# A change to a kernel

A Trainium2 kernel in raw Bass. Each change is traced through the code before it is run; then its result is given, and at the end why.

## The inputs

From the reference program:

~~~python
kernel_name = 'mk_gnn_resnorm_d2_gnn_r8_6b0fd6'
~~~

The reference program's inputs, by name, type and shape:

~~~text
x: float32 [6250, 256]
src: int32 [106250]
dst: int32 [106250]
edge_type_500: int32 [106250]
edge_weight: float32 [106250]
L1_gnn_relation_emb: float32 [500, 256]
L1_gnn_msg_w: float32 [4, 64, 64]
L1_gnn_msg_b: float32 [4, 64]
L1_gnn_upd_w: float32 [4, 64, 64]
L1_gnn_upd_b: float32 [4, 64]
L1_gnn_gate_w: float32 [1, 256]
L1_gnn_gate_b: float32 [1]
~~~

## The kernel

This version passes the check below. Parts that the changes do not touch are left out, as marked.

~~~python
from contextlib import ExitStack
import concourse.bass as bass
from concourse import mybir
ALU = mybir.AluOpType
ACT = mybir.ActivationFunctionType
F32 = mybir.dt.float32
BF16 = mybir.dt.bfloat16
I32 = mybir.dt.int32
AX_X = mybir.AxisListType.X
ds = bass.ds
P = 128
UNROLL = 4
COPIES = UNROLL
def build_gnn(nc, x, src, dst, edge_type, edge_weight, rel, msg_w, msg_b, upd_w, upd_b, gate_w, gate_b, out):
    N, C = x.shape
    H = C // 2
    E = src.shape[0]
    R = rel.shape[0]
    NB = -(-N // P)
    NBX = NB + 1
    LAST = N - (NB - 1) * P
    ER = max(d for d in range(1, P + 1) if E % d == 0)
    EC = E // ER
    T = -(-((E + NB * (P - 1)) // P) // (2 * UNROLL)) * 2 * UNROLL
    G = T // UNROLL
    PAIRS = G // 2
    RT = max(d for d in range(1, P + 1) if R % d == 0)
    RK = R // RT
    W0 = H + 2
    W1 = C + 2
    ROWS = -(-(N + P) // P) * P
    EPS = 1e-5
    B4 = 4
    CB = C // B4
    NCUM = NBX + 3
    FB = 5
    assert EC % FB == 0 and C == 2 * P
    rec_dram = nc.dram_tensor("edge_records", [E + P, 4], F32).ap()
    sum_dram = [nc.dram_tensor(f"source_sums_{k}", [ROWS, W0], F32).ap() for k in range(COPIES)]
    h_dram = nc.dram_tensor("scaled_nodes", [NB * P, W1], F32).ap()
    r_dram = nc.dram_tensor("gated_relations", [R, W1], F32).ap()
    x_halves = x.rearrange("n (h c) -> (n h) c", h=2)
    with ExitStack() as ctx:
        def sb(name, shape, dt):
            return ctx.enter_context(nc.sbuf_tensor(name, shape, dt))
        def sem(name):
            return ctx.enter_context(nc.semaphore(name))
        bank = [ctx.enter_context(nc.psum_tensor(f"bank{k}", [P, 512], F32)) for k in range(8)]
        nodes = sb("nodes", [P, NBX * C], F32)
# ... lines 50 to 53 left out
        tile_block = sb("tile_block", [1, T], I32)
# ... lines 55 to 97 left out
        ring = sb("ring", [P, 2 * UNROLL * W1 * 2], F32)
        hg = [ring[:, q * UNROLL * W1:(q + 1) * UNROLL * W1] for q in range(2)]
        rg = [ring[:, (2 + q) * UNROLL * W1:(3 + q) * UNROLL * W1] for q in range(2)]
        xg = [ring[:, q * UNROLL * H:(q + 1) * UNROLL * H] for q in range(2)]
        combined = [ring[:, (2 * H + q * W0) * UNROLL:(2 * H + (q + 1) * W0) * UNROLL] for q in range(2)]
        same = ring[:, 2 * (H + W0) * UNROLL:(3 * H + 2 * W0) * UNROLL]
        same_earlier = ring[:, (3 * H + 2 * W0) * UNROLL:(4 * H + 2 * W0) * UNROLL]
        spread_sb = ring[:, (4 * H + 2 * W0) * UNROLL:(5 * H + 2 * W0) * UNROLL]
# ... lines 106 to 114 left out
        gather_idx = [sb(f"gather_idx{q}", [P, UNROLL], I32) for q in range(2)]
        type_idx = [sb(f"type_idx{q}", [P, UNROLL], I32) for q in range(2)]
        scatter_idx = [sb(f"scatter_idx{q}", [P, UNROLL], I32) for q in range(2)]
        product = [sb(f"product{q}", [P, UNROLL * W1], F32) for q in range(2)]
        assert RK <= UNROLL
        rel_sb, rel_out = product[0][:, 0:RK * C], product[1][:, 0:RK * W1]
        sums4 = [ring[:, q * COPIES * W0:(q + 1) * COPIES * W0] for q in range(2)]
        sums = sb("sums", [P, W0], F32)
        y_node = [sb(f"y_node{q}", [P, C], F32) for q in range(2)]
        deg_dst = sb("deg_dst", [P, NB], F32)
# ... lines 125 to 168 left out
        idx_ready = sem("idx_ready")
        x_gathered = [sem(f"x_gathered{q}") for q in range(2)]
        local_ready = sem("local_ready")
        onehot_ready = sem("onehot_ready")
        onehot_w_ready = sem("onehot_w_ready")
        not_neg_ready = sem("not_neg_ready")
        valid_ready = sem("valid_ready")
        src_rel_ready = sem("src_rel_ready")
        key_ready = sem("key_ready")
        keys_spread = sem("keys_spread")
        same_ready = sem("same_ready")
        same_earlier_ready = sem("same_earlier_ready")
        n_earlier_ready = sem("n_earlier_ready")
        degree_ready = sem("degree_ready")
        first_ready = sem("first_ready")
        scatter_idx_ready = sem("scatter_idx_ready")
        spread_done = sem("spread_done")
        spread_copied = sem("spread_copied")
        summed = sem("summed")
        acc0_added = sem("acc0_added")
        combined_done = sem("combined_done")
        combined_copied = sem("combined_copied")
        added = sem("added")
        sums_in = [sem(f"sums_in{q}") for q in range(2)]
        block_summed = sem("block_summed")
        deg_src_ready = sem("deg_src_ready")
        rdeg_ready = sem("rdeg_ready")
        y_ready = sem("y_ready")
        stats_ready = sem("stats_ready")
        var_ready = sem("var_ready")
        eps_added = sem("eps_added")
        roots_ready = sem("roots_ready")
        rroots_ready = sem("rroots_ready")
        x1_ready = sem("x1_ready")
        deg_dst_ready = sem("deg_dst_ready")
        root_dst_ready = sem("root_dst_ready")
        dst_scale_ready = sem("dst_scale_ready")
        h_built = sem("h_built")
        h_stored = [sem(f"h_stored{q}") for q in range(2)]
        acc1_zero = sem("acc1_zero")
        idx1_ready = sem("idx1_ready")
        rows_gathered = [sem(f"rows_gathered{q}") for q in range(2)]
        local1_ready = sem("local1_ready")
        onehot1_ready = sem("onehot1_ready")
# ... lines 213 to 230 left out
        out_stored = [sem(f"out_stored{q}") for q in range(2)]
        def tiles(ap, n):
            return ap.rearrange("p (s c) -> p s c", s=n)
        block = ctx.enter_context(nc.Block())
        @block.sync
        def _(sp):
            def as_rows(a):
                return a.rearrange("(p c) -> p c", p=ER)
            sp.dma_start(dst_i, as_rows(dst)).then_inc(edges_in, 16)
            sp.dma_start(src_i, as_rows(src)).then_inc(edges_in, 16)
            sp.dma_start(wgt_f, as_rows(edge_weight)).then_inc(edges_in, 16)
            sp.dma_start(typ_i, as_rows(edge_type)).then_inc(edges_in, 16)
            sp.dma_start(next_dst[0:ER - 1, :], as_rows(dst)[1:ER, 0:1], allow_slow_non_contiguous=True).then_inc(edges_in, 16)
            sp.dma_start(tiles(nodes[:, 0:(NB - 1) * C], NB - 1),
                         x[0:(NB - 1) * P, :].rearrange("(b p) c -> p b c", p=P)).then_inc(x_in, 16)
            sp.wait_ge(tail_zero, 1)
            sp.dma_start(nodes[0:LAST, (NB - 1) * C:NB * C], x[(NB - 1) * P:N, :]).then_inc(x_tail_in, 16)
            sp.wait_ge(acc0_zero, 1)
            for k in range(COPIES):
                sp.dma_start(sum_dram[k].rearrange("(p r) c -> p (r c)", p=P),
                             acc0[:, 0:ROWS // P * W0]).then_inc(zeroed, 16)
            sp.wait_ge(tables_ready, 1)
            sp.wait_ge(rec_ready, 1)
            with sp.Fori(0, PAIRS) as i:
                for s in range(2 * UNROLL):
                    off = sp.value_load(tile_offset[0:1, ds(i * (2 * UNROLL) + s, 1)], min_val=0, max_val=E)
                    sp.dma_start(records[:, ds(i * (8 * UNROLL) + 4 * s, 4)],
                                 rec_dram[ds(off, P), :]).then_inc(rec_in, 16)
                sp.wait_ge(rec_in, i * (32 * UNROLL) + 32 * UNROLL)
                sp.sem_inc(wait_holder, 1)
            sp.wait_ge(added, G * UNROLL * 16)
            def load_sums(b, q):
                for k in range(COPIES):
                    sp.dma_start(sums4[q][:, k * W0:(k + 1) * W0], sum_dram[k][ds(b * P, P), :]).then_inc(sums_in[q], 16)
            def store_h(b, q, n):
                sp.wait_ge(h_built, n + 2)
                sp.dma_start(h_dram[ds(b * P, P), :], h_rows[q]).then_inc(h_stored[q], 16)
            load_sums(0, 0)
            load_sums(1, 1)
            with sp.Fori(0, (NB - 1) // 2 - 1) as i:
                for q in range(2):
                    sp.wait_ge(block_summed, i * 2 + (q + 1))
                    load_sums(i * 2 + (q + 2), q)
                    store_h(i * 2 + q, q, i * 2 + (q + 1))
            sp.wait_ge(block_summed, NB - 2)
            load_sums(NB - 1, 0)
            store_h(NB - 3, 0, NB - 2)
            store_h(NB - 2, 1, NB - 1)
            store_h(NB - 1, 0, NB)
            def store_out(b, q, n, rows=P):
                sp.wait_ge(out_built, n)
                sp.dma_start(out[ds(b * P, rows), :], y_out[q][0:rows, :]).then_inc(out_stored[q], 16)
            with sp.Fori(0, (NB - 1) // 2) as i:
                for q in range(2):
                    store_out(i * 2 + q, q, i * 2 + (q + 1))
            store_out(NB - 1, 0, NB, LAST)
            sp.wait_ge(out_stored[0], 16 * ((NB + 1) // 2))
            sp.wait_ge(out_stored[1], 16 * (NB // 2))
        @block.gpsimd
        def _(pool):
# ... lines 291 to 298 left out
            pool.iota(iota_t, pattern=[[1, T]], base=0, channel_multiplier=0,
                      allow_small_or_imprecise_dtypes=True).then_inc(const_iota, 1)
            pool.memset(nodes[:, (NB - 1) * C:NBX * C], 0.0).then_inc(tail_zero, 1)
            pool.memset(pad_rec[:, 0:1], float(2 * NBX * P)).then_inc(const_iota, 1)
            pool.memset(pad_rec[:, 1:4], 0.0).then_inc(const_iota, 1)
# ... lines 304 to 307 left out
                           tiles(rel_out[0:RT, :], RK)).then_inc(rel_stored, 16)
            pool.wait_ge(rec_built, 4)
            pool.wait_ge(disorder_set, 1)
            unsorted = pool.value_load(disorder[0:1, 0:1], min_val=0, max_val=2 * E)
            with pool.If(unsorted < 1):
                pool.dma_start(rec_dram[0:E, :].rearrange("(p c) f -> p (c f)", p=ER), rec4).then_inc(rec_stored, 16)
                pool.wait_ge(rec_stored, 16)
            with pool.Else():
                pool.wait_ge(pos_ready, 1)
                with pool.Fori(0, EC // FB) as j:
                    pool.tensor_copy(fb_idx[0:ER, :], pos_i[:, ds(j * FB, FB)]).then_inc(fb_copied, 1)
                    pool.tensor_copy(fb_rec[0:ER, :], rec4[:, ds(j * (4 * FB), 4 * FB)]).then_inc(fb_copied, 1)
                    pool.wait_ge(fb_copied, j * 2 + 2)
                    pool.sem_inc(wait_holder, 1)
                    for s in range(FB):
                        pool.indirect_dma_start(rec_dram[0:E, :], bass.IndirectOffsetOnAxis(ap=fb_idx[0:ER, s:s + 1], axis=0),
                                                fb_rec[0:ER, 4 * s:4 * s + 4], None).then_inc(rec_stored, 16)
                    pool.wait_ge(rec_stored, j * (16 * FB) + 16 * FB)
                    pool.sem_inc(wait_holder, 1)
            pool.wait_ge(pad_stored, 16)
            pool.sem_inc(rec_ready, 1)
            def gathers(n, q):
                pool.wait_ge(idx_ready, n)
                pool.wait_ge(summed, n)
                pool.sem_inc(wait_holder, 1)
                for s in range(UNROLL):
                    pool.indirect_dma_start(xg[q][:, s * H:(s + 1) * H], None, x_halves,
                                            bass.IndirectOffsetOnAxis(ap=gather_idx[q][:, s:s + 1], axis=0)
                                            ).then_inc(x_gathered[q], 16)
            def scatters(n, q, first=False):
                pool.wait_ge(scatter_idx_ready, n)
                pool.wait_ge(degree_ready, n)
                pool.wait_ge(combined_copied, n)
                if not first:
                    pool.wait_ge(added, (n - 1) * (16 * UNROLL))
                pool.sem_inc(wait_holder, 1)
                for s in range(UNROLL):
                    pool.indirect_dma_start(sum_dram[s], bass.IndirectOffsetOnAxis(ap=scatter_idx[q][:, s:s + 1], axis=0),
                                            combined[q][:, s * W0:(s + 1) * W0], None,
                                            compute_op=ALU.add).then_inc(added, 16)
            gathers(1, 0)
            pool.wait_ge(zeroed, 16 * COPIES)
            gathers(2, 1)
            scatters(1, 0, first=True)
            with pool.Fori(1, PAIRS) as i:
                gathers(i * 2 + 1, 0)
                scatters(i * 2, 1)
                gathers(i * 2 + 2, 1)
                scatters(i * 2 + 1, 0)
            scatters(G, 1)
            pool.wait_ge(rel_stored, 16)
            pool.wait_ge(h_stored[0], 16 * ((NB + 1) // 2))
            pool.wait_ge(h_stored[1], 16 * (NB // 2))
            with pool.Fori(0, PAIRS) as i:
                for q in range(2):
                    n = i * 2 + (q + 1)
                    pool.wait_ge(idx1_ready, n)
                    pool.wait_ge(product_ready, n)
                    pool.sem_inc(wait_holder, 1)
                    for s in range(UNROLL):
                        pool.indirect_dma_start(hg[q][:, s * W1:(s + 1) * W1], None, h_dram,
                                                bass.IndirectOffsetOnAxis(ap=gather_idx[q][:, s:s + 1], axis=0)
                                                ).then_inc(rows_gathered[q], 16)
                        pool.indirect_dma_start(rg[q][:, s * W1:(s + 1) * W1], None, r_dram,
                                                bass.IndirectOffsetOnAxis(ap=type_idx[q][:, s:s + 1], axis=0)
                                                ).then_inc(rows_gathered[q], 16)
            def add_bias(b, q, n):
                pool.wait_ge(bias_added, n)
                pool.sem_inc(wait_holder, 1)
                pool.tensor_tensor(x_bias[q], nodes[:, ds(b * C, C)], upd_bias[:, :], ALU.add).then_inc(x_bias_ready, 1)
            pool.wait_ge(product_ready, G + 2)
            with pool.Fori(0, (NB - 1) // 2) as i:
# ... lines 380 to 383 left out
        def _(act):
            def blocks(w):
                return [[w[0], w[1], w[2], w[3]], [w[1], w[0], w[3], w[2]],
                        [w[2], w[3], w[0], w[1]], [w[3], w[2], w[1], w[0]]]
# ... lines 388 to 408 left out
            for k in range(2):
                act.wait_ge(prep_pe, 3 + k)
                act.copy(both_t[:, k * C:(k + 1) * C], bank[6 + k][:, 0:C]).then_inc(fold_ready, 1)
            act.wait_ge(prep_pe, 5)
            act.copy(msg_bias[:, :], bank[5][:, 0:C]).then_inc(fold_ready, 1)
            act.wait_ge(gate_lin, RK + 1)
            act.activation(gate[0:RT, :], gate_z[0:RT, :], ACT.Sigmoid, bias=gate_bb[0:RT, :]).then_inc(gate_ready, 1)
            def rec_col(i, q, f):
                return records[:, ds(i * (8 * UNROLL) + 4 * UNROLL * q, 4 * UNROLL)].rearrange(
                    "p (s f) -> p s f", f=4)[:, :, f]
            def indices(i, q, peel):
                act.wait_ge(rec_in, i * (32 * UNROLL) + 32 * UNROLL)
                if not peel:
                    act.wait_ge(x_gathered[q], i * (16 * UNROLL))
                act.activation(gather_idx[q][:, :], rec_col(i, q, 1), ACT.Copy, scale=2.0, bias=1.0).then_inc(idx_ready, 1)
            def copies(i, q, peel):
                n = i * 2 + (q + 1)
                act.wait_ge(spread_done, n)
                act.copy(spread_sb, bank[2][:, :]).then_inc(spread_copied, 1)
                act.wait_ge(combined_done, n)
                if not peel:
                    act.wait_ge(added, (n - 2) * (16 * UNROLL))
                act.copy(tiles(combined[q], UNROLL)[:, :, 0:H], tiles(bank[3][:, :], UNROLL)).then_inc(combined_copied, 1)
            indices(0, 0, True)
            indices(0, 1, True)
            copies(0, 0, True)
            indices(1, 0, False)
            copies(0, 1, True)
            with act.Fori(1, PAIRS - 1) as i:
                indices(i, 1, False)
                copies(i, 0, False)
                indices(i + 1, 0, False)
                copies(i, 1, False)
            indices(PAIRS - 1, 1, False)
            copies(PAIRS - 1, 0, False)
            copies(PAIRS - 1, 1, False)
            act.sem_inc(h_built, 2)
            act.wait_ge(rel_stored, 16)
            act.wait_ge(deg_dst_ready, 1)
            act.activation(root_dst[:, :], deg_dst[:, :], ACT.Sqrt).then_inc(root_dst_ready, 1)
            def node_roots(q, n):
                act.wait_ge(eps_added, n)
                act.activation(roots[q][:, :], under_root[q][:, :], ACT.Sqrt).then_inc(roots_ready, 1)
            def scaled_rows(b, q, n, i):
                act.wait_ge(x1_ready, n)
                if i is not None:
                    act.wait_ge(h_stored[q], i * 16)
                act.mul(h_rows[q][:, 0:C], nodes[:, ds(b * C, C)], rroots[q][:, 0:1])
                act.copy(h_rows[q][:, C:C + 2], rroots[q][:, :]).then_inc(h_built, 1)
            node_roots(0, 1)
            node_roots(1, 2)
            scaled_rows(0, 0, 1, None)
            node_roots(0, 3)
            scaled_rows(1, 1, 2, None)
            with act.Fori(1, (NB - 1) // 2) as i:
                for q in range(2):
# ... lines 465 to 467 left out
            def indices1(i, q, peel):
                if not peel:
                    act.wait_ge(rows_gathered[q], i * (32 * UNROLL))
                act.copy(gather_idx[q][:, :], rec_col(i, q, 1))
                act.copy(type_idx[q][:, :], rec_col(i, q, 3)).then_inc(idx1_ready, 1)
            for q in range(2):
                indices1(0, q, True)
            with act.Fori(1, PAIRS) as i:
                for q in range(2):
                    indices1(i, q, False)
            def stage(b, q):
                act.copy(staged[q][:, 0:C], nodes[:, ds(b * C, C)])
                act.copy(staged[q][:, C:2 * C], acc1[:, ds(b * W1, C)]).then_inc(staged_ready, 1)
            def copy_turned(q, n):
                act.wait_ge(turned_done, n)
                act.copy(turned[q][:, :], bank[q][:, :]).then_inc(turned_copied, 1)
            def root(q, n):
                act.wait_ge(eps1_added, n)
                act.activation(roots[q][:, 1:2], under_root[q][:, 1:2], ACT.Sqrt).then_inc(std_ready, 1)
# ... lines 487 to 502 left out
        def _(dve):
            count = [0]
            def link(ins):
                count[0] += 1
                ins.then_inc(prep, 1)
                dve.wait_ge(prep, count[0])
# ... lines 509 to 511 left out
            dve.wait_ge(const_iota, 7)
            dve.tensor_scalar(ident[:, :], iota_free[:, :], iota_part[:, :], None, ALU.is_equal).then_inc(const_done, 1)
            dve.tensor_scalar(earlier[:, :], iota_free[:, :], iota_part[:, :], None, ALU.is_lt).then_inc(const_done, 1)
            dve.tensor_scalar(later[:, :], iota_free[:, :], iota_part[:, :], None, ALU.is_gt).then_inc(const_done, 1)
            dve.wait_ge(edges_in, 80)
            rec_fields = rec4.rearrange("p (c f) -> p f c", f=4)
# ... lines 518 to 556 left out
            TH = T // 2
# ... lines 558 to 563 left out
            link(dve.tensor_scalar(tile_offset[:, :], off_f, float(E), None, ALU.min))
            dve.tensor_scalar(tile_block[:, :], tile_base[0:1, :], 1.0 / P, None, ALU.mult).then_inc(tables_ready, 1)
            dve.wait_ge(weights_in, 16 * (2 * B4 * B4 + 5))
            link(dve.memset(rel_out[0:RT, :], 0.0))
# ... lines 568 to 571 left out
            dve.wait_ge(gate_lin, RK)
            dve.tensor_reduce(gate_z[0:RT, :], tiles(rel_out[0:RT, :], RK), AX_X, ALU.add).then_inc(gate_lin, 1)
            dve.wait_ge(gate_ready, 1)
            for k in range(RK):
                link(dve.tensor_scalar(rel_out[0:RT, k * W1:k * W1 + C], rel_sb[0:RT, k * C:(k + 1) * C],
                                       gate[0:RT, k:k + 1], None, ALU.mult))
            dve.tensor_copy(tiles(rel_out[0:RT, :], RK)[:, :, C:C + 1].rearrange("p k a -> p (k a)"),
                            gate[0:RT, :]).then_inc(rel_ready, 1)
            link(dve.tensor_copy(upd_bias[:, :].rearrange("p (c b) -> p b c", b=B4),
                                 bias_raw[:, :].rearrange("p (b c) -> p b c", b=B4)))
            unsorted = dve.value_load(disorder[0:1, 0:1], min_val=0, max_val=2 * E)
            with dve.If(unsorted > 0):
                dve.wait_ge(prep_pe, 9)
# ... lines 585 to 587 left out
                with dve.Fori(0, NB) as b:
                    base = b * 5 + (NB + 2)
                    dve.tensor_scalar(work_b, dst_f, limits[0:ER, ds(b, 1)], None, ALU.is_ge).then_inc(counted, 1)
                    dve.wait_ge(counted, base + 1)
                    dve.scalar_tensor_tensor(out=work_b, in0=dst_f, scalar=limits[0:ER, ds(b + 1, 1)], in1=work_b,
                                             op0=ALU.is_lt, op1=ALU.mult).then_inc(counted, 1)
                    dve.wait_ge(counted, base + 2)
                    dve.tensor_tensor_scan(work_c, ones[0:ER, 0:1].broadcast_to([ER, EC]), work_b,
                                           first_pos[0:ER, ds(b, 1)], ALU.mult, ALU.add).then_inc(counted, 1)
                    dve.wait_ge(counted, base + 3)
                    dve.tensor_tensor(work_c, work_c, work_b, ALU.mult).then_inc(counted, 1)
                    dve.wait_ge(counted, base + 4)
                    dve.tensor_tensor(pos, pos, work_c, ALU.add).then_inc(counted, 1)
                    dve.wait_ge(counted, base + 5)
                dve.tensor_copy(pos_i, pos).then_inc(pos_ready, 1)
            for q in range(2):
                link(dve.memset(combined[q], 0.0))
            dve.wait_ge(zeroed, 16 * COPIES)
            dve.wait_ge(x_in, 16)
            dve.wait_ge(x_tail_in, 16)
            def field(i, q, f):
                return records[:, ds(i * (8 * UNROLL) + 4 * UNROLL * q, 4 * UNROLL)].rearrange(
                    "p (s f) -> p s f", f=4)[:, :, f]
            def bcast(ap):
                return ap.unsqueeze(2).broadcast_to([P, UNROLL, P])
            def every(ap):
                return ap.unsqueeze(1).broadcast_to([P, UNROLL, P])
            def keys(i, q):
                n = i * 2 + (q + 1)
# ... lines 617 to 620 left out
                dve.wait_ge(local_ready, n)
                dve.tensor_scalar(not_neg[:, :], local[q][:, :], 0.0, None, ALU.is_ge).then_inc(not_neg_ready, 1)
                dve.wait_ge(not_neg_ready, n)
                dve.scalar_tensor_tensor(out=valid[:, :], in0=local[q][:, :], scalar=float(P), in1=not_neg[:, :],
                                         op0=ALU.is_lt, op1=ALU.mult).then_inc(valid_ready, 1)
                dve.wait_ge(valid_ready, n)
                dve.scalar_tensor_tensor(out=src_rel[q][:, :], in0=field(i, q, 1), scalar=spare[:, :], in1=valid[:, :],
                                         op0=ALU.subtract, op1=ALU.mult).then_inc(src_rel_ready, 1)
                dve.wait_ge(src_rel_ready, n)
                dve.tensor_scalar(src_key[q][:, :], src_rel[q][:, :], spare[:, :], None, ALU.add).then_inc(key_ready, 1)
                dve.wait_ge(summed, n)
                dve.tensor_tensor(tiles(onehot[q][:, :], UNROLL), every(iota_free[:, :]), bcast(local[q][:, :]),
                                  ALU.is_equal).then_inc(onehot_ready, 1)
                dve.wait_ge(onehot_ready, n)
                dve.tensor_tensor(tiles(onehot_w[q][:, :], UNROLL), tiles(onehot[q][:, :], UNROLL),
                                  bcast(field(i, q, 2)), ALU.mult).then_inc(onehot_w_ready, 1)
            def equal_sources(q, n):
                dve.wait_ge(keys_spread, n)
                dve.tensor_tensor(tiles(same, UNROLL), tiles(bank[q][:, :], UNROLL), bcast(src_key[q][:, :]),
                                  ALU.is_equal).then_inc(same_ready, 1)
            def first_of_equal(q, n, peel):
                dve.wait_ge(same_ready, n)
                dve.tensor_tensor(tiles(same_earlier, UNROLL), tiles(same, UNROLL), every(earlier[:, :]),
                                  ALU.mult).then_inc(same_earlier_ready, 1)
                if not peel:
                    dve.wait_ge(added, (n - 2) * (16 * UNROLL))
                dve.tensor_reduce(tiles(combined[q], UNROLL)[:, :, H], tiles(same, UNROLL), AX_X,
                                  ALU.add).then_inc(degree_ready, 1)
                dve.wait_ge(same_earlier_ready, n)
                dve.tensor_reduce(n_earlier[:, :], tiles(same_earlier, UNROLL), AX_X, ALU.add).then_inc(n_earlier_ready, 1)
                dve.wait_ge(n_earlier_ready, n)
                dve.scalar_tensor_tensor(out=first_rel[:, :], in0=n_earlier[:, :], scalar=0.0, in1=src_rel[q][:, :],
                                         op0=ALU.is_equal, op1=ALU.mult).then_inc(first_ready, 1)
                dve.wait_ge(first_ready, n)
                dve.tensor_scalar(scatter_idx[q][:, :], first_rel[:, :], spare[:, :], None,
                                  ALU.add).then_inc(scatter_idx_ready, 1)
            def add_sums(i, q, n):
                dve.wait_ge(summed, n + 2)
                for s in range(UNROLL):
                    b = dve.value_load(tile_block[0:1, ds(i * (2 * UNROLL) + (q * UNROLL + s), 1)], min_val=0, max_val=NB)
                    here = acc0[:, ds(b * W0, H + 1)]
                    dve.wait_ge(acc0_added, n * UNROLL + s)
                    dve.tensor_tensor(here, here, bank[4 + s // 2][:, (s % 2) * C:(s % 2) * C + H + 1],
                                      ALU.add).then_inc(acc0_added, 1)
            def edges0(i, peel=False, last=False):
                for q in range(2):
                    n = i * 2 + (q + 1)
                    equal_sources(q, n)
                    if q == 0:
                        keys(i, 1)
                    elif not last:
                        keys(i + 1, 0)
                    first_of_equal(q, n, peel)
                    add_sums(i, q, n)
            dve.sem_inc(acc0_added, UNROLL)
            keys(0, 0)
            edges0(0, peel=True)
# ... lines 678 to 681 left out
            dve.wait_ge(acc0_added, UNROLL * (G + 1))
            dve.tensor_scalar(deg_dst[:, :], acc0[:, 0:NB * W0].rearrange("p (b w) -> p b w", w=W0)[:, :, H], 1.0, None,
                              ALU.max).then_inc(deg_dst_ready, 1)
            dve.wait_ge(deg_dst_ready, 1)
# ... lines 686 to 689 left out
            def mean_and_var(q, n, y_sem, stats_sem, var_sem, eps_sem):
                dve.bn_stats(stats[:, :], y_node[q][:, :]).then_inc(stats_sem, 1)
                dve.wait_ge(stats_sem, n)
                dve.sem_inc(wait_holder, 1)
                dve.bn_aggr(mean_var[q][:, :], stats[:, :]).then_inc(var_sem, 1)
                dve.wait_ge(var_sem, n)
                dve.tensor_scalar(under_root[q][:, 1:2], mean_var[q][:, 1:2], EPS, None, ALU.add).then_inc(eps_sem, 1)
            def residual0(b, q, n, i):
                dve.wait_ge(sums_in[q], i * (16 * COPIES) + 16 * COPIES)
                dve.tensor_reduce(sums[:, :], sums4[q].rearrange("p (k c) -> p c k", k=COPIES), AX_X,
                                  ALU.add).then_inc(block_summed, 1)
                dve.wait_ge(block_summed, n)
                dve.tensor_scalar(under_root[q][:, 0:1], sums[:, H:H + 1], 1.0, None, ALU.max).then_inc(deg_src_ready, 1)
                dve.scalar_tensor_tensor(out=y_node[q][:, H:C], in0=acc0[:, ds(b * W0, H)], scalar=rdeg_dst[:, ds(b, 1)],
                                         in1=nodes[:, ds(b * C + H, H)], op0=ALU.mult, op1=ALU.add).then_inc(y_ready, 1)
                dve.wait_ge(deg_src_ready, n)
                dve.reciprocal(rdeg_src[:, :], under_root[q][:, 0:1]).then_inc(rdeg_ready, 1)
                dve.wait_ge(rdeg_ready, n)
                dve.scalar_tensor_tensor(out=y_node[q][:, 0:H], in0=sums[:, 0:H], scalar=rdeg_src[:, 0:1],
                                         in1=nodes[:, ds(b * C, H)], op0=ALU.mult, op1=ALU.add).then_inc(y_ready, 1)
                dve.wait_ge(y_ready, n * 2)
                mean_and_var(q, n, y_ready, stats_ready, var_ready, eps_added)
            def normalise0(b, q, n):
                dve.wait_ge(roots_ready, n)
                dve.wait_ge(h_built, n)
                dve.reciprocal(rroots[q][:, :], roots[q][:, :]).then_inc(rroots_ready, 1)
                dve.wait_ge(rroots_ready, n)
                dve.tensor_scalar(nodes[:, ds(b * C, C)], y_node[q][:, :], mean_var[q][:, 0:1], rroots[q][:, 1:2],
                                  ALU.subtract, ALU.mult).then_inc(x1_ready, 1)
            residual0(0, 0, 1, 0)
# ... lines 720 to 726 left out
            def onehots(i, q):
                n = i * 2 + (q + 1)
                dve.tensor_tensor(local[q][:, :], field(i, q, 0),
                                  tile_base[:, ds(i * (2 * UNROLL) + q * UNROLL, UNROLL)],
                                  ALU.subtract).then_inc(local1_ready, 1)
                dve.wait_ge(local1_ready, n)
                dve.wait_ge(summed1, n)
                dve.tensor_tensor(tiles(onehot_w[q][:, :], UNROLL), every(iota_free[:, :]), bcast(local[q][:, :]),
                                  ALU.is_equal).then_inc(onehot1_ready, 1)
            def products(i, q):
                dve.wait_ge(rows_gathered[q], i * (32 * UNROLL) + 32 * UNROLL)
                dve.tensor_tensor(product[q][:, :], hg[q], rg[q], ALU.mult).then_inc(product_ready, 1)
            def add_sums1(i, q):
                n = i * 2 + (q + 1)
                dve.wait_ge(summed1, n + 2)
                for s in range(UNROLL):
                    b = dve.value_load(tile_block[0:1, ds(i * (2 * UNROLL) + (q * UNROLL + s), 1)], min_val=0, max_val=NB)
                    here = acc1[:, ds(b * W1, C + 1)]
                    dve.wait_ge(acc1_added, n * UNROLL + s)
                    dve.tensor_tensor(here, here, bank[4 * q + s][:, 0:C + 1], ALU.add).then_inc(acc1_added, 1)
            dve.sem_inc(product_ready, 2)
            dve.sem_inc(acc1_added, UNROLL)
# ... lines 749 to 767 left out
            def residual1(b, q, n):
                dve.wait_ge(linear_done, n)
                dve.scalar_tensor_tensor(out=agg_part, in0=msg_bias[:, :], scalar=acc1[:, ds(b * W1 + C, 1)],
                                         in1=bank[4 + q][:, 0:C], op0=ALU.mult, op1=ALU.add).then_inc(agg_ready, 1)
                dve.wait_ge(agg_ready, n)
                dve.scalar_tensor_tensor(out=y_node[q][:, :], in0=agg_part, scalar=dst_scale[:, ds(b, 1)],
                                         in1=bank[2 + q][:, 0:C], op0=ALU.mult, op1=ALU.add).then_inc(linear_taken, 1)
                dve.wait_ge(linear_taken, n + 2)
                dve.wait_ge(x_bias_ready, n)
                dve.tensor_tensor(y_node[q][:, :], y_node[q][:, :], x_bias[q], ALU.add).then_inc(bias_added, 1)
                dve.wait_ge(bias_added, n + 2)
                mean_and_var(q, n, bias_added, stats1_ready, var1_ready, eps1_added)
            def normalise1(q, n, i):
                dve.wait_ge(std_ready, n)
                dve.reciprocal(rroots[q][:, 1:2], roots[q][:, 1:2]).then_inc(rstd_ready, 1)
                dve.wait_ge(rstd_ready, n)
                if i is not None:
                    dve.wait_ge(out_stored[q], i * 16)
                dve.tensor_scalar(y_out[q], y_node[q][:, :], mean_var[q][:, 0:1], rroots[q][:, 1:2],
                                  ALU.subtract, ALU.mult).then_inc(out_built, 1)
# ... lines 788 to 791 left out
            residual1(1, 1, 2)
            normalise1(0, 1, None)
            residual1(2, 0, 3)
            normalise1(1, 2, None)
            with dve.Fori(1, (NB - 1) // 2) as i:
                residual1(i * 2 + 1, 1, i * 2 + 2)
# ... lines 798 to 802 left out
        def _(pe):
# ... lines 804 to 806 left out
            for k in range(2):
                for o in range(2):
                    mm = pe.transpose(bank[6 + k][:, o * P:(o + 1) * P],
                                      w_nat[:, (2 + o) * C + k * P:(2 + o) * C + (k + 1) * P], ident[:, :])
                mm.then_inc(prep_pe, 1)
            pe.wait_ge(fold_ready, 2)
            for k in range(2):
                for o in range(2):
                    mm = pe.matmul(bank[6 + k][:, 0:C], w_nat[:, o * C + k * P:o * C + (k + 1) * P],
                                   upd_t[:, o * C:(o + 1) * C], start=(o == 0), stop=(o == 1))
                mm.then_inc(prep_pe, 1)
            for o in range(2):
                mm = pe.matmul(bank[5][:, 0:C], bias_col[:, o:o + 1].broadcast_to([P, P]),
                               upd_t[:, o * C:(o + 1) * C], start=(o == 0), stop=(o == 1))
            mm.then_inc(prep_pe, 1)
            pe.wait_ge(counted, NB)
            pe.matmul(bank[4][0:NBX, 0:1], cum[0:ER, 0:NBX], ones[0:ER, 0:1], start=True, stop=True)
# ... lines 824 to 831 left out
            TH = T // 2
            for k in range(2):
                for f in range(2):
                    mm = pe.matmul(bank[4 + 2 * k + f][:, 0:TH],
                                   starts[0:NBX, (7, 5)[f]:(7, 5)[f] + 1].broadcast_to([NBX, P]),
                                   in_block[:, k * TH:(k + 1) * TH], start=True, stop=True)
            mm.then_inc(prep_pe, 1)
            pe.matmul(bank[3][0:ER, 0:NBX], later[0:ER, 0:ER], bucket[0:ER, :], start=True, stop=False)
            pe.matmul(bank[3][0:ER, 0:NBX], ones[0:ER, 0:ER], cum[0:ER, 0:NBX], start=False,
                      stop=True).then_inc(prep_pe, 1)
            pe.sem_inc(summed, 2)
            pe.wait_ge(x_in, 16)
            pe.wait_ge(x_tail_in, 16)
            pe.wait_ge(tables_ready, 1)
            def spread_keys(q, n):
                pe.wait_ge(key_ready, n)
                for s in range(UNROLL):
                    mm = pe.matmul(bank[q][:, s * P:(s + 1) * P], src_key[q][:, s:s + 1].broadcast_to([P, P]),
                                   ident[:, :], start=True, stop=True)
                mm.then_inc(keys_spread, 1)
            def edges0(i, last=False):
                for q in range(2):
                    n = i * 2 + (q + 1)
                    pe.wait_ge(onehot_w_ready, n)
                    pe.wait_ge(same_ready, n)
                    for s in range(UNROLL):
                        mm = pe.matmul(bank[2][:, s * P:(s + 1) * P], onehot_w[q][:, s * P:(s + 1) * P],
                                       same[:, s * P:(s + 1) * P], start=True, stop=True)
                    mm.then_inc(spread_done, 1)
                    if not (last and q):
                        spread_keys(1 - q, n + 1)
                    pe.wait_ge(x_gathered[q], i * (16 * UNROLL) + 16 * UNROLL)
                    pe.wait_ge(acc0_added, n * UNROLL)
                    for s in range(UNROLL):
                        c0 = (s % 2) * C
                        pe.matmul(bank[4 + s // 2][:, c0:c0 + H], onehot_w[q][:, s * P:(s + 1) * P],
                                  xg[q][:, s * H:(s + 1) * H], start=True, stop=True)
                        mm = pe.matmul(bank[4 + s // 2][:, c0 + H:c0 + H + 1], onehot[q][:, s * P:(s + 1) * P],
                                       ones_bf[:, :], start=True, stop=True)
                    mm.then_inc(summed, 1)
                    pe.wait_ge(spread_copied, n)
                    for s in range(UNROLL):
                        b = pe.value_load(tile_block[0:1, ds(i * (2 * UNROLL) + (q * UNROLL + s), 1)],
                                          min_val=0, max_val=NB)
                        mm = pe.matmul(bank[3][:, s * P:(s + 1) * P], spread_sb[:, s * P:(s + 1) * P],
                                       nodes[:, ds(b * C, H)], start=True, stop=True)
                    mm.then_inc(combined_done, 1)
            spread_keys(0, 1)
            with pe.Fori(0, PAIRS - 1) as i:
                edges0(i)
            edges0(PAIRS - 1, last=True)
            pe.sem_inc(summed1, 2)
            with pe.Fori(0, PAIRS) as i:
                for q in range(2):
                    n = i * 2 + (q + 1)
                    pe.wait_ge(onehot1_ready, n)
                    pe.wait_ge(product_ready, n + 2)
                    pe.wait_ge(acc1_added, n * UNROLL)
                    for s in range(UNROLL):
                        mm = pe.matmul(bank[4 * q + s][:, 0:C + 1], onehot_w[q][:, s * P:(s + 1) * P],
                                       product[q][:, s * W1:s * W1 + C + 1], start=True, stop=True)
                    mm.then_inc(summed1, 1)
            def turn(q, n):
                pe.wait_ge(staged_ready, n)
                for k in range(4):
                    mm = pe.transpose(bank[q][:, k * P:(k + 1) * P], staged[q][:, k * P:(k + 1) * P], ident[:, :])
                mm.then_inc(turned_done, 1)
            def node_products(q, n):
                pe.wait_ge(turned_copied, n)
                pe.wait_ge(linear_taken, n)
                for m, w in enumerate((upd_t, both_t)):
                    for k in range(2):
                        mm = pe.matmul(bank[2 + 2 * m + q][:, 0:C], turned[q][:, (2 * m + k) * P:(2 * m + k + 1) * P],
                                       w[:, k * C:(k + 1) * C], start=(k == 0), stop=(k == 1))
                mm.then_inc(linear_done, 1)
            pe.wait_ge(acc1_added, UNROLL * (G + 1))
            turn(0, 1)
# ... lines 909 to 913 left out
_INS = ['x', 'src', 'dst', 'edge_type_500', 'edge_weight', 'L1_gnn_relation_emb', 'L1_gnn_msg_w', 'L1_gnn_msg_b',
        'L1_gnn_upd_w', 'L1_gnn_upd_b', 'L1_gnn_gate_w', 'L1_gnn_gate_b']
def kernel(**inputs):
# ... lines 917 to 919 left out
    from concourse.bass_utils import run_bass_kernel_spmd as _run
    nc = _bacc.Bacc("TRN2", target_bir_lowering=False, num_devices=1)
    arrays, args = {}, []
    for name in _INS:
        a = _np.ascontiguousarray(inputs[name])
        arrays[f"in_{name}_dram"] = a
        args.append(nc.dram_tensor(f"in_{name}_dram", a.shape, _mybir.dt.from_np(a.dtype), kind="ExternalInput").ap())
    shape = tuple(inputs['x'].shape)
    args.append(nc.dram_tensor("out_0_dram", shape, _mybir.dt.float32, kind="ExternalOutput").ap())
# ... lines 929 to 932 left out
~~~

## The check

Each version is built for the chip and then run in the instruction-level simulator with its race detector on. The run must end, and the outputs must be finite and agree with the reference within bounds. A version can fail by a data race, a semaphore race, a deadlock, NaN or inf, wrong values, a read of memory that it has not written, or a refusal by the build. The simulator fills memory that was never written with NaN and refuses most reads of bytes that still belong to an earlier tile. The race detector takes semaphore waits and drains, with what follows from them, as order. Queue order serves between TensorE's matmuls and transposes, except in the row-tile case below; on another engine it does not order a compute instruction's write after an earlier compute instruction's read, whatever the distance. It also counts as data races, when nothing orders them, two engines on one PSUM bank and 32-partition quadrant, reads included; two matmuls from different row tiles of one tiling mode into one bank and quadrant; and two Pool instructions in which different Q7 cores both read or both write the same 16 partitions, the cores being counted from each operand's start partition. A wait on an engine's compute instruction covers its earlier compute instructions. Most reads of SBUF or PSUM bytes last written under another tensor's name are refused, padding included.

## Change 1, to the kernel above

~~~diff
--- before.py
+++ after.py
@@ -188,7 +188,7 @@
         acc0_added = sem("acc0_added")
         combined_done = sem("combined_done")
         combined_copied = sem("combined_copied")
-        added = sem("added")
+        added = [sem(f"added{s}") for s in range(UNROLL)]
         sums_in = [sem(f"sums_in{q}") for q in range(2)]
         block_summed = sem("block_summed")
         deg_src_ready = sem("deg_src_ready")
@@ -258,7 +258,8 @@
                                  rec_dram[ds(off, P), :]).then_inc(rec_in, 16)
                 sp.wait_ge(rec_in, i * (32 * UNROLL) + 32 * UNROLL)
                 sp.sem_inc(wait_holder, 1)
-            sp.wait_ge(added, G * UNROLL * 16)
+            for s in range(UNROLL):
+                sp.wait_ge(added[s], G * 16)
             def load_sums(b, q):
                 for k in range(COPIES):
                     sp.dma_start(sums4[q][:, k * W0:(k + 1) * W0], sum_dram[k][ds(b * P, P), :]).then_inc(sums_in[q], 16)
@@ -326,35 +327,45 @@
                     pool.sem_inc(wait_holder, 1)
             pool.wait_ge(pad_stored, 16)
             pool.sem_inc(rec_ready, 1)
-            def gathers(n, q):
+            def may_gather(n):
                 pool.wait_ge(idx_ready, n)
                 pool.wait_ge(summed, n)
                 pool.sem_inc(wait_holder, 1)
-                for s in range(UNROLL):
-                    pool.indirect_dma_start(xg[q][:, s * H:(s + 1) * H], None, x_halves,
-                                            bass.IndirectOffsetOnAxis(ap=gather_idx[q][:, s:s + 1], axis=0)
-                                            ).then_inc(x_gathered[q], 16)
-            def scatters(n, q, first=False):
+            def gather(s, q):
+                pool.indirect_dma_start(xg[q][:, s * H:(s + 1) * H], None, x_halves,
+                                        bass.IndirectOffsetOnAxis(ap=gather_idx[q][:, s:s + 1], axis=0)
+                                        ).then_inc(x_gathered[q], 16)
+            def may_add(n):
                 pool.wait_ge(scatter_idx_ready, n)
                 pool.wait_ge(degree_ready, n)
                 pool.wait_ge(combined_copied, n)
+                pool.sem_inc(wait_holder, 1)
+            def add_rows(s, q, n, first=False):
                 if not first:
-                    pool.wait_ge(added, (n - 1) * (16 * UNROLL))
-                pool.sem_inc(wait_holder, 1)
+                    pool.wait_ge(added[s], (n - 1) * 16)
+                    pool.sem_inc(wait_holder, 1)
+                pool.indirect_dma_start(sum_dram[s], bass.IndirectOffsetOnAxis(ap=scatter_idx[q][:, s:s + 1], axis=0),
+                                        combined[q][:, s * W0:(s + 1) * W0], None,
+                                        compute_op=ALU.add).then_inc(added[s], 16)
+            def gathers_and_adds(n, q, first=False):
+                may_gather(n + 1)
+                gather(0, 1 - q)
+                may_add(n)
                 for s in range(UNROLL):
-                    pool.indirect_dma_start(sum_dram[s], bass.IndirectOffsetOnAxis(ap=scatter_idx[q][:, s:s + 1], axis=0),
-                                            combined[q][:, s * W0:(s + 1) * W0], None,
-                                            compute_op=ALU.add).then_inc(added, 16)
-            gathers(1, 0)
+                    if s:
+                        gather(s, 1 - q)
+                    add_rows(s, q, n, first)
+            may_gather(1)
+            for s in range(UNROLL):
+                gather(s, 0)
             pool.wait_ge(zeroed, 16 * COPIES)
-            gathers(2, 1)
-            scatters(1, 0, first=True)
+            gathers_and_adds(1, 0, first=True)
             with pool.Fori(1, PAIRS) as i:
-                gathers(i * 2 + 1, 0)
-                scatters(i * 2, 1)
-                gathers(i * 2 + 2, 1)
-                scatters(i * 2 + 1, 0)
-            scatters(G, 1)
+                gathers_and_adds(i * 2, 1)
+                gathers_and_adds(i * 2 + 1, 0)
+            may_add(G)
+            for s in range(UNROLL):
+                add_rows(s, 1, G)
             pool.wait_ge(rel_stored, 16)
             pool.wait_ge(h_stored[0], 16 * ((NB + 1) // 2))
             pool.wait_ge(h_stored[1], 16 * (NB // 2))
@@ -427,7 +438,8 @@
                 act.copy(spread_sb, bank[2][:, :]).then_inc(spread_copied, 1)
                 act.wait_ge(combined_done, n)
                 if not peel:
-                    act.wait_ge(added, (n - 2) * (16 * UNROLL))
+                    for s in range(UNROLL):
+                        act.wait_ge(added[s], (n - 2) * 16)
                 act.copy(tiles(combined[q], UNROLL)[:, :, 0:H], tiles(bank[3][:, :], UNROLL)).then_inc(combined_copied, 1)
             indices(0, 0, True)
             indices(0, 1, True)
@@ -643,7 +655,8 @@
                 dve.tensor_tensor(tiles(same_earlier, UNROLL), tiles(same, UNROLL), every(earlier[:, :]),
                                   ALU.mult).then_inc(same_earlier_ready, 1)
                 if not peel:
-                    dve.wait_ge(added, (n - 2) * (16 * UNROLL))
+                    for s in range(UNROLL):
+                        dve.wait_ge(added[s], (n - 2) * 16)
                 dve.tensor_reduce(tiles(combined[q], UNROLL)[:, :, H], tiles(same, UNROLL), AX_X,
                                   ALU.add).then_inc(degree_ready, 1)
                 dve.wait_ge(same_earlier_ready, n)
@@ -860,6 +873,13 @@
                     mm.then_inc(spread_done, 1)
                     if not (last and q):
                         spread_keys(1 - q, n + 1)
+                    pe.wait_ge(spread_copied, n)
+                    for s in range(UNROLL):
+                        b = pe.value_load(tile_block[0:1, ds(i * (2 * UNROLL) + (q * UNROLL + s), 1)],
+                                          min_val=0, max_val=NB)
+                        mm = pe.matmul(bank[3][:, s * P:(s + 1) * P], spread_sb[:, s * P:(s + 1) * P],
+                                       nodes[:, ds(b * C, H)], start=True, stop=True)
+                    mm.then_inc(combined_done, 1)
                     pe.wait_ge(x_gathered[q], i * (16 * UNROLL) + 16 * UNROLL)
                     pe.wait_ge(acc0_added, n * UNROLL)
                     for s in range(UNROLL):
@@ -869,13 +889,6 @@
                         mm = pe.matmul(bank[4 + s // 2][:, c0 + H:c0 + H + 1], onehot[q][:, s * P:(s + 1) * P],
                                        ones_bf[:, :], start=True, stop=True)
                     mm.then_inc(summed, 1)
-                    pe.wait_ge(spread_copied, n)
-                    for s in range(UNROLL):
-                        b = pe.value_load(tile_block[0:1, ds(i * (2 * UNROLL) + (q * UNROLL + s), 1)],
-                                          min_val=0, max_val=NB)
-                        mm = pe.matmul(bank[3][:, s * P:(s + 1) * P], spread_sb[:, s * P:(s + 1) * P],
-                                       nodes[:, ds(b * C, H)], start=True, stop=True)
-                    mm.then_inc(combined_done, 1)
             spread_keys(0, 1)
             with pe.Fori(0, PAIRS - 1) as i:
                 edges0(i)
~~~

### Trace

1. The hunks, in order.
- `added` becomes four semaphores `added[s]`.
- SP waits for each `added[s]` at `G * 16` before `load_sums`.
- Pool: `gathers`/`scatters` become `may_gather`, `gather`, `may_add`, `add_rows` and `gathers_and_adds`. Gathers of group n+1 alternate with adds of group n. The hunk touches `xg`, `combined`, `gather_idx`, `scatter_idx`, `sum_dram`, `x_gathered`.
- ACT `copies` waits for four semaphores at `(n - 2) * 16`.
- DVE `first_of_equal` does the same.
- PE: the block of `spread_copied`, bank 3 matmuls and `combined_done` moves ahead of `x_gathered`, the sums in banks 4 and 5, and `summed`.

2. Counts of `added[s]`. `add_rows(s, q, n)` waits for `(n - 1) * 16`, then issues one DMA adding 16. Group 1 has no wait and takes it to 16; group 2 waits for 16 and gives 32; group G waits for `(G-1)*16` and gives `16G`. Only one DMA per semaphore is in flight, so partial increments cannot stand for an earlier DMA. The Trainium skill's DMA page asks for exactly that, one semaphore per in-flight slot. The accumulating writes to one `sum_dram[s]` are also one after another, and each copy has its own tensor.

3. Reuse of `combined[q]` and `scatter_idx[q]`. For n=3, ACT and DVE wait for 16 on all four, meaning group 1's adds ended. DVE writes `scatter_idx[q]` after its wait in the same function. That is enough, since group n-2 used the same q.

4. Can Pool deadlock now? `gathers_and_adds(n)` needs `combined_copied >= n` before gathers 1..3 of group n+1.
- n=1: group 1 is fully gathered; `may_gather(2)` needs `summed >= 2`, given by `pe.sem_inc(summed, 2)`. `may_add(1)` needs PE's group 1 bank 3 block, which needs only `spread_copied` 1 and the keys; `spread_keys(1, 2)` needs `key_ready` 2, which DVE gives before its `summed` wait.
- Middle n: ACT's `copies` for n is preceded by indices for n+1, waiting for `x_gathered` of group n-1. Those gathers were all issued by `gathers_and_adds(n-2)`. PE's bank 3 block for n follows sums n-1, whose rows came from the same call.
- DVE reaches `scatter_idx_ready` n before `add_sums` n, which alone waits for `summed >= n + 2`; before it stands `keys(n+1)`, needing `summed >= n + 1`, group n-1's sums.
- Last: `may_add(G)` needs group G's bank 3 block, now ahead of its sums.
No cycle results.

5. PSUM banks after the move. Bank 3 of group n is written after `spread_copied` n; ACT's read of bank 3 for n-1 precedes that copy on ACT, and a wait on ACT covers it. Bank 2 for n+1 comes after PE's wait for `spread_copied` n. Banks 4 and 5 keep `pe.wait_ge(acc0_added, n * UNROLL)`. `spread_sb` is rewritten after `spread_done` n+1, which PE issues after its group n reads.

6. `xg` inside the loop: gather n+1 into `xg[1-q]` needs `summed >= n + 1`, so group n-1's sums, the last reader, are finished. `gather_idx[q]` is rewritten after `x_gathered[q]` at `i * 64`. At phase 1, `indices1(0, q, True)` has no such wait, but ACT earlier passed `deg_dst_ready`, given after `dve.wait_ge(acc0_added, UNROLL * (G + 1))`. That covers all sums, hence all gathers. Closed.

7. What did the old position of `combined_done` carry? Formerly, PE's sums for n and its wait on `x_gathered` preceded `combined_done` n. Anyone who saw `combined_done` G also knew that `xg` had been written and read. Now it follows only the sums of G-1. Who relied on this at the end? SP's next action after the `added` waits is `load_sums(0, 0)` and `load_sums(1, 1)`, with no other wait.

8. Bytes, with H=128, W0=130, UNROLL=COPIES=4, in ring columns:
- `xg[0]` 0:512, `xg[1]` 512:1024.
- `combined[0]` 1024:1544, `combined[1]` 1544:2064.
- `sums4[0]` 0:520, `sums4[1]` 520:1040.
So `sums4[0]` covers 8 columns of `xg[1]`, and `sums4[1]` covers its other 504. Both are views of `ring`, one tensor.

9. Group G has q=1 and reads `xg[1]`. Is its last read ordered before SP's loads? The chain behind `added[s] >= 16G` is: `add_rows(s, 1, G)`, `may_add(G)`, then `scatter_idx_ready`, `degree_ready` and `combined_copied` at G. ACT's last copy waited for `combined_done` G. PE's earlier instructions there are sums up to G-1, the spread of G and the bank 3 matmuls of G. The sums of G, reading `xg[q][:, s * H:(s + 1) * H]`, come later on PE. DVE's `scatter_idx_ready` G is before `add_sums`, so `summed` G+2 is not behind it either. In the old order, the same chain did include these reads.

10. Does Pool supply the missing order? Pool's last `may_gather` is for G, with `summed >= G`, group G-2's sums. It never waits for `x_gathered`. Gathers for group G into `xg[1]` are issued before the adds of G, but the DMA page of the Trainium skill says issue order on a queue does not order completion. ACT's `indices(PAIRS - 1, 1, False)` waits for `x_gathered[1] >= (PAIRS-1)*64`, one group short. So nothing here orders group G's sums before SP's loads.

11. The other overlapped part, `combined[0]` columns 1024:1040, was last read by group G-1's add; `added[s] >= 16G` covers it. `sums4[0]` 0:512 over `xg[0]` is covered by the sums of G-1, which precede `combined_done` G. Only `xg[1]` is open.

12. Later uses: `nodes` is rewritten by DVE after `sums_in`, hence after all bank 3 reads. Phase 1's writes to the ring follow `h_stored`. The left-out parts of `keys` do not touch SP's order after the sums of G, as PE waits before those sums for `onehot_w_ready` G, which `keys` gives at its end.

13. Weighing: the counts, the Pool interleave and the banks hold. The fault is the lost order between group G's PE reads of `xg[1]` and SP's loads over the same columns. Timing may well leave the values right, since the adds and their DMAs take time, but no semaphore orders the accesses. No earlier fault is seen, so the race detector is expected to report a data race on `ring` at the hand-over from the edge loop to `load_sums`.

Verdict before the run: it fails with a data race (chance of passing: 6 in 100).

### Result

The version failed with a data race.

~~~text
RaceCondition: Single-core race (core 0)
WRITE(ring) without proper synchronization with prior op READ(ring) which is PE instruction #4413, but this WRITE is only synchronized with PE instructions through #4412. The current op is SDMA packets on HWDGE queue of SP (qSPDynamicHW) engines 0,1,2,3,4,5,6,7,8,9,10,11,12,13,14,15 (#894 on engine 0).
Prior Instruction I-3390 :  PE Matmult wait:S[acc0_added]>=880 out=[dt.float32@bank4_set:[[512, 128], [1, 128]]] in=[dt.float32@ring_set+512:[[4128, 128], [1, 128]], dt.float32@onehot_w1_set:[[512, 128], [1, 128]]] start_tensor_calc=True stop_tensor_calc=True tile_size=(128, 128) tile_position=(0, 0) 
Current Instruction I-295 :  SP DMACopy out=[dt.float32@ring_set+390:[[4128, 128], [1, 130]]] in=[dt.float32@source_sums_3_set:[[130, 128], [1, 130]]] queue=qSPDynamicHW mode=Copy oob_is_err=True cce_op=AluOpType.bypass single_packet=False ant_dge_precooked=True  update:S[sums_in0]+=16
~~~

## Trying a fix

Step 9 found it: PE #4413 waits for 880 = 4G, so G is 220, and reads `xg[1]` from column 512; SP's copy 3 of `sums4[0]` writes 390:520. SP is to wait for `summed` at G + 2, which also closes `load_sums(1, 1)`.

~~~diff
--- before.py
+++ after.py
@@ -261,4 +261,5 @@
             for s in range(UNROLL):
                 sp.wait_ge(added[s], G * 16)
+            sp.wait_ge(summed, G + 2)
             def load_sums(b, q):
                 for k in range(COPIES):
~~~

PE starts `summed` at 2 and adds one per group, so G + 2 is reached only by the last sum of group G, after PE's full `x_gathered[1]` wait. SP's loads then follow both the gather writes and the reads. No cycle arises, since those sums need only gathers and DVE's earlier additions. The remaining risk is a second order lost by the moved block; the printed phase 1 waits appear to cover the rest. Chance of passing: 92 in 100.

The patched version passed the check.

The run confirms that the one wait closes the reported race and that no second one shows; the patched version was not run on a chip. It cures the fault. It gives up a small overlap: copies 0 to 2 of `sums4[0]` end at column 390, clear of `xg[1]`, yet wait too. "need only gathers and DVE's earlier additions" is false: before those sums PE also waits for `onehot_w_ready`, `same_ready` and `spread_copied`. Group G's adds already stand behind those three, and none of them needs SP's loads, so there is still no cycle.

## Why change 1 failed

The check's rule decides: between engines, only semaphore waits and drains, with what follows from them, give order. Before the change the sums preceded `combined_done` on PE, and a wait on an engine's compute instruction covers its earlier compute instructions.

On a chip nothing orders the two either: the Trainium skill says engines run in parallel and synchronise only through semaphores. Corruption is possible; whether timing would hide it was not run.

The trace in hindsight. The forecast was right. Steps 7 to 9 decided it, and they hold. Group G's gather writes against the same loads are not named by the message. The patched version's pass also agrees with steps 2 to 6 on the new counts, interleave and banks in the simulator, though it tested no hunk alone. Step 4 leaned partly on `keys`, whose opening lines are left out, though the waits it used are printed.

To carry over. When a block that signals completion is moved ahead of other accesses or waits on the same engine, list every later wait that covered them only through that signal, especially at the hand-over where another phase reuses the bytes under a different view.
